# A change to a kernel

A Trainium2 kernel in raw Bass for eight cores. Each change is traced through the code before it is run; then its result is given, and at the end why.

## The inputs

From the reference program:

~~~python
kernel_name = 'mk_seq_postln_d1_jaxref_1024_ce3937'
def setup_inputs(seed: int = 0):
    np.random.seed(seed)
    _w = jnp.asarray
    def _L0_attn_setup():
        import jax, jax.numpy as jnp
        import numpy as np
        HEADS = 16
        NUM_CHUNKS = 8
        key = jax.random.key(seed)
        ks = jax.random.split(key, 6)
        B, T, C = (4, 4096, 1024)
        s = 1.0 / np.sqrt(C)
        x = jax.random.normal(ks[0], (B, T, C), jnp.float32)
        Wqkv = jax.random.normal(ks[1], (3 * C, C), jnp.float32) * s
        Wout = jax.random.normal(ks[2], (C, C), jnp.float32) * s
        bout = jnp.zeros((C,), jnp.float32)
        Wl1 = jax.random.normal(ks[3], (64, 1), jnp.float32)
        bl1 = jnp.zeros((64,), jnp.float32)
        Wl2 = jax.random.normal(ks[4], (HEADS, 64), jnp.float32) * 0.125
        bl2 = jnp.zeros((HEADS,), jnp.float32)
        return dict(x=x, Wqkv=Wqkv, Wout=Wout, bout=bout, Wl1=Wl1, bl1=bl1, Wl2=Wl2, bl2=bl2)
    _L0_attn_in = _L0_attn_setup()
    def _L0_ffn_setup():
        import jax, jax.numpy as jnp
        import numpy as np
        E = 8
        key = jax.random.key(seed)
        k0, k1, k2, k3 = jax.random.split(key, 4)
        B, S, H, F = (4, 4096, 1024, 4096)
        x = jax.random.normal(k0, (B, S, H), jnp.float32)
        Wr = jax.random.normal(k1, (E, H), jnp.float32) * 0.02
        W1 = jax.random.normal(k2, (E, H, F), jnp.float32) * 0.02
        b1 = jnp.zeros((E, F), jnp.float32)
        W2 = jax.random.normal(k3, (E, F, H), jnp.float32) * 0.02
        b2 = jnp.zeros((E, H), jnp.float32)
        return {'x': x, 'Wr': Wr, 'W1': W1, 'b1': b1, 'W2': W2, 'b2': b2}
    _L0_ffn_in = _L0_ffn_setup()
    _d = {
        "L0_attn_x": _L0_attn_in["x"],
        "L0_attn_Wqkv": _L0_attn_in["Wqkv"],
        "L0_attn_Wout": _L0_attn_in["Wout"],
        "L0_attn_bout": _L0_attn_in["bout"],
        "L0_attn_Wl1": _L0_attn_in["Wl1"],
        "L0_attn_bl1": _L0_attn_in["bl1"],
        "L0_attn_Wl2": _L0_attn_in["Wl2"],
        "L0_attn_bl2": _L0_attn_in["bl2"],
        "L0_ffn_Wr": _L0_ffn_in["Wr"],
        "L0_ffn_W1": _L0_ffn_in["W1"],
        "L0_ffn_b1": _L0_ffn_in["b1"],
        "L0_ffn_W2": _L0_ffn_in["W2"],
        "L0_ffn_b2": _L0_ffn_in["b2"],
    }
    _x0 = _d["L0_attn_x"]
    _d["L0_attn_x"] = jax.random.normal(jax.random.fold_in(jax.random.key(seed), 1), (8, 2048, 1024), dtype=_x0.dtype)
    del _x0
    return _d
~~~

## The kernel

This version passes the check below. Parts that the changes do not touch are left out, as marked.

~~~python
import numpy as np
import ml_dtypes
import concourse.bass as bass
import concourse.mybir as mybir
from concourse.bass_utils import run_bass_kernel_spmd
F32 = mybir.dt.float32
BF16 = mybir.dt.bfloat16
I32 = mybir.dt.int32
AF = mybir.ActivationFunctionType
ALU = mybir.AluOpType
AX = mybir.AxisListType
T = 2048
C = 1024
H = 16
FF = 4096
NE = 8
EPS = 1e-5
MAGIC = 0x5F1FFFF9
K1 = 0.703952253
K2 = 2.38924456
NP = 32
NU = 64
NT = 16
HS = 70
SEM_NAMES = (
    "cst", "lc", "c_id", "bout_in", "b2_in", "pos", "iota", "logpos", "h1", "small",
    "lam_mm", "lam", "lam0", "lsplit", "c_sel",
    "tr_mm", "tr_out", "b6_mm", "b6_out", "b7_mm", "b7_out", "sc_mm", "av_mm", "av_out",
    "mx", "ex", "rc", "psc", "xb", "bn", "mv", "lnv", "rs", "nw", "nrm", "nrmb",
    "h_mm", "gelu", "y_mm", "z2", "rt_mm", "rt_sb", "rtt_mm", "rsm", "rex", "p7", "nmr",
    "x1id", "xb2", "bn2", "mv2", "lnv2", "rs2", "nrm2",
) + tuple(f"wq{j}" for j in range(8)) + tuple(f"wk{j}" for j in range(8)) \
  + tuple(f"wv{n}" for n in range(4)) + tuple(f"wo{n}" for n in range(4)) \
  + tuple(f"xt{b}{n}" for b in range(2) for n in range(4)) \
  + tuple(f"lam_in{i}" for i in range(4)) \
  + tuple(f"xr_in{i}" for i in range(6)) + tuple(f"z_st{i}" for i in range(6)) \
  + tuple(f"w1img{i}" for i in range(4)) + tuple(f"w2img{i}" for i in range(8)) \
  + tuple(f"w1_in{i}" for i in range(4)) + tuple(f"w2_in{i}" for i in range(8)) \
  + tuple(f"x1_in{i}" for i in range(2)) + tuple(f"out{i}" for i in range(4))
WO_HS = [23 + 2 * w for w in range(16)] + [57, 59, 61, 63, 64, 65, 66, 67]
WO_BY_HS = {i: w for w, i in enumerate(WO_HS)}
# ... lines 42 to 45 left out
SLOT = [(t + 2) % 6 for t in range(NT)]
TURN = [SLOT[:t].count(SLOT[t]) for t in range(NT)]
def x_chunk_at(i):
    s, r = divmod(i - 2, 16)
    return (s + 1, r // 2) if 1 <= s <= 2 and r in (0, 2, 4, 6) else None
TR_USERS = []
B6_USERS = []
B7_USERS = []
for i in range(HS):
    g, odd = divmod(i, 2)
    if i >= 6:
        TR_USERS.append(("t", i - 6))
    if not odd:
        if g < NP:
            B6_USERS.append(("q", g))
            B7_USERS += [("l", g), ("k", g)]
    else:
        if g == 0:
            B6_USERS.append(("v", 0))
        if g + 1 < NP:
            B6_USERS.append(("v", g + 1))
    if i in WO_BY_HS:
        B7_USERS.append(("wo", WO_BY_HS[i]))
# ... lines 69 to 72 left out
TR_AT = {b: n + 1 for n, b in enumerate(TR_USERS)}
B6_AT = {b: n + 1 for n, b in enumerate(B6_USERS)}
B7_AT = {b: n + 1 for n, b in enumerate(B7_USERS)}
def build_nc():
    nc = bass.Bass("TRN2", target_bir_lowering=False, dynamic_dma_scratch_size=16384)
    x_d = nc.dram_tensor("x", [T, C], F32, kind="ExternalInput")
    xt_d = nc.dram_tensor("xt", [4, 128, 4096], F32, kind="ExternalInput")
    wqk_d = nc.dram_tensor("wqk", [16, 128, 1024], F32, kind="ExternalInput")
    wv_d = nc.dram_tensor("wv", [4, 128, 2048], F32, kind="ExternalInput")
    wo_d = nc.dram_tensor("wo", [4, 128, 2048], F32, kind="ExternalInput")
    bout_d = nc.dram_tensor("bout", [C], F32, kind="ExternalInput")
    cst_d = nc.dram_tensor("cst", [128, 160], F32, kind="ExternalInput")
    lc_d = nc.dram_tensor("lc", [128, 88], F32, kind="ExternalInput")
    w1_d = nc.dram_tensor("w1", [C, FF], F32, kind="ExternalInput")
    w2_d = nc.dram_tensor("w2", [FF, C], F32, kind="ExternalInput")
    b2_d = nc.dram_tensor("b2", [C], F32, kind="ExternalInput")
    out_d = nc.dram_tensor("out", [T, C], F32, kind="ExternalOutput")
    w1img_d = nc.dram_tensor("w1img", [128, 32768], BF16, kind="Internal")
    w2img_d = nc.dram_tensor("w2img", [128, 32768], BF16, kind="Internal")
    z1_d = nc.dram_tensor("z1d", [T, C], F32, kind="Internal")
    sel_np = np.zeros((64, 8, 2, 64), dtype=ml_dtypes.bfloat16)
    for j in range(48):
        sel_np[j, (j % 16) // 2, j % 2, :] = 1.0
    sel_d = nc.inline_tensor(sel_np.reshape(64, 1024), name="csel")
    ident_bf_d = nc.inline_tensor(np.eye(128, dtype=ml_dtypes.bfloat16), name="cidbf")
    A = nc.alloc_sbuf_tensor
    at = nc.alloc_sbuf_tensor_at
    identbf = A("identbf", [128, 128], BF16)
# ... lines 101 to 109 left out
    lnt = A("lnt", [128, 4], F32)
    posb = A("posb", [128, 8], F32)
# ... lines 112 to 115 left out
    lsc = A("lsc", [128, 512], F32)
    x1T = A("x1T", [128, 16384], BF16)
    w1f = A("w1f", [128, 8192], BF16)
    wqkvT = A("wqkvT", [128, 24576], BF16)
    hT = A("hT", [128, 16384], BF16)
    w2sb = A("w2sb", [128, 32768], BF16)
    bbc = A("bbc", [128, 1024], F32)
    xres = A("xres", [128, 2048], F32)
    a_x1T = nc.lookup_mloc(x1T).addr
# ... lines 125 to 127 left out
    a_w2 = nc.lookup_mloc(w2sb).addr
    w1r = at("w1r", [128, 24576], BF16, offset=a_wq)
    xT = at("xT", [128, 8192], BF16, offset=a_h)
# ... lines 131 to 133 left out
    pex = at("pex", [128, 4096], BF16, offset=a_w2)
    pts = at("pts", [128, 2048], BF16, offset=a_w2 + 8192)
    lams = at("lams", [128, 1024], F32, offset=a_w2 + 12288)
    lamq = at("lamq", [64, 2048], BF16, offset=a_w2 + 20480)
    sel = at("sel", [64, 1024], BF16, offset=a_w2 + 24576)
    x1bf = at("x1bf", [128, 2048], BF16, offset=a_w2 + 28672)
    woT = at("woT", [128, 8192], BF16, offset=a_w2 + 32768)
    aoT = at("aoT", [128, 8192], BF16, offset=a_w2 + 49152)
    xring = at("xring", [128, 4096], F32, offset=a_w1f)
    h1 = at("h1", [64, 2048], F32, offset=a_x1T)
    lamrow = at("lamrow", [16, 2048], F32, offset=a_x1T + 8192)
    iota = at("iota_sb", [64, 512], F32, offset=a_x1T + 16384)
    lc = at("lc_sb", [128, 88], F32, offset=a_x1T + 18432)
    lhi = at("lhi", [16, 2048], BF16, offset=a_x1T + 20480)
    lmid = at("lmid", [16, 2048], BF16, offset=a_x1T + 24576)
    llo = at("llo", [16, 2048], BF16, offset=a_x1T + 28672)
    wl1col, bl1col, bl2col = lc[0:64, 16:17], lc[0:64, 17:18], lc[0:16, 18:19]
    identf = cst[:, 32:160]
    sc_ps = nc.alloc_psum_tensor("sc_ps", [128, 2048], F32)
    tr_ps = nc.alloc_psum_tensor("tr_ps", [128, 1024], BF16)
    av_ps = nc.alloc_psum_tensor("av_ps", [128, 512], F32)
    b6_ps = nc.alloc_psum_tensor("b6_ps", [128, 512], F32)
    b7_ps = nc.alloc_psum_tensor("b7_ps", [128, 512], F32)
    y_ps = (tr_ps[:, :].bitcast(F32), av_ps[:, :], b6_ps[:, :], b7_ps[:, :])
    sem = {s: nc.alloc_semaphore(name=s) for s in SEM_NAMES}
    def ap(t, row, np_, p0, c0, *dims):
        return bass.AP(t, p0 * row + c0, [[row, np_], *[list(d) for d in dims]])
    def xa(t, jh=None):
        buf, o = (xring, SLOT[t] * 1024) if SLOT[t] < 4 else (xres, (SLOT[t] - 4) * 1024)
        if jh is None:
            return buf[:, o:o + 1024]
        return buf[:, o + jh * 512:o + jh * 512 + 512]
    def xf(t, jh=None):
        o = (t % 2) * 1024
        if jh is None:
            return xres[:, o:o + 1024]
        return xres[:, o + jh * 512:o + jh * 512 + 512]
    def rows(d, t):
        return bass.AP(d, t * 128 * 1024, [[1024, 128], [1, 1024]])
    def w1_at(f, cc):
        fb, f8 = divmod(f, 8)
        if fb == 3:
            return w1f[:, cc * 1024 + f8 * 128:cc * 1024 + f8 * 128 + 128]
        o = fb * 8192 + cc * 1024 + f8 * 128
        return w1r[:, o:o + 128]
    W2_PLACE = (0, 1, 2, 4, 5, 6, 7, 3)
    def w2_at(f, jh):
        o = W2_PLACE[f // 4] * 4096 + (f % 4) * 1024 + jh * 512
        return w2sb[:, o:o + 512]
    def sync_program(e):
        e.dma_start(cst[:, :], cst_d.ap()).then_inc(sem["cst"], 16)
        e.dma_start(identbf[:, :], ident_bf_d.ap()).then_inc(sem["c_id"], 16)
        e.dma_start(sel[:, :], sel_d.ap()).then_inc(sem["c_sel"], 16)
        e.wait_ge(sem["lam0"], 1)
        for s in range(4):
            e.wait_ge(sem["lsplit"], 4 * s + 4)
            for n, part in enumerate((lhi, lmid, llo)):
                e.dma_start(ap(lamq, 2048, 16, 16 * n, s * 512, (1, 512)),
                            ap(part, 2048, 16, 0, s * 512, (1, 512))).then_inc(sem[f"lam_in{s}"], 16)
        e.dma_start(bbc[:, :], bass.AP(bout_d, 0, [[0, 128], [1, 1024]])).then_inc(sem["bout_in"], 16)
        for step in range(36):
            if 5 <= step < 11:
                e.wait_ge(sem["b7_out"], B7_AT[("k", step)])
                xa_load(e, step - 5)
            if step in Z1_STEP:
                z1_store(e, Z1_STEP[step])
            if step - 3 in Z1_STEP and Z1_STEP[step - 3] + 6 < NT:
                xa_load(e, Z1_STEP[step - 3] + 6)
            if step == 31:
                e.wait_ge(sem["b6_mm"], B6_AT[("v", 31)])
                e.wait_ge(sem["b7_mm"], B7_AT[("k", 31)])
                for fb in range(3):
                    e.wait_ge(sem[f"w1img{fb}"], 128)
                    e.dma_start(w1r[:, fb * 8192:fb * 8192 + 8192],
                                bass.AP(w1img_d, fb * 8192, [[32768, 128], [1, 8192]])).then_inc(sem[f"w1_in{fb}"], 16)
        for t in range(11, 14):
            z1_store(e, t)
        e.wait_ge(sem["nrmb"], 2)
        for t in range(10, 14):
            e.wait_ge(sem[f"z_st{SLOT[t]}"], 16 * (TURN[t] + 1))
        e.wait_ge(sem["w1img3"], 128)
        e.dma_start(w1f[:, :], bass.AP(w1img_d, 3 * 8192, [[32768, 128], [1, 8192]])).then_inc(sem["w1_in3"], 16)
        z1_store(e, 14)
        e.wait_ge(sem["b7_mm"], B7_AT[("wo", 31)])
        for n in range(3, 7):
            w2_load(e, n)
        z1_store(e, 15)
        e.wait_ge(sem["xb"], 16)
        e.dma_start(bbc[:, :], bass.AP(b2_d, 0, [[0, 128], [1, 1024]])).then_inc(sem["b2_in"], 16)
        e.wait_ge(sem["tr_mm"], TR_AT[("x1", 15)])
        w2_load(e, 7)
        for t in range(2):
            e.wait_ge(sem["nrmb"], 3 + t)
            e.wait_ge(sem[f"z_st{SLOT[14 + t]}"], 16 * (TURN[14 + t] + 1))
            e.dma_start(xf(t), rows(z1_d, t)).then_inc(sem[f"x1_in{t}"], 16)
        for t in range(NT):
            for jh in range(2):
                e.wait_ge(sem["nrm2"], 2 * t + jh + 1)
                e.dma_start(bass.AP(out_d, t * 128 * 1024 + jh * 512, [[1024, 128], [1, 512]]),
                            xf(t, jh)).then_inc(sem[f"out{2 * (t % 2) + jh}"], 16)
            if t + 2 < NT:
                e.wait_ge(sem[f"out{2 * (t % 2)}"], 16 * (t // 2 + 1))
                e.wait_ge(sem[f"out{2 * (t % 2) + 1}"], 16 * (t // 2 + 1))
                e.dma_start(xf(t), rows(z1_d, t + 2)).then_inc(sem[f"x1_in{t % 2}"], 16)
        for n in range(4):
            e.wait_ge(sem[f"out{n}"], 128)
        e.nop()
    def z1_store(e, t):
        e.wait_ge(sem["b7_out"], B7_AT[("wo", 2 * t + 1)])
        e.dma_start(rows(z1_d, t), xa(t)).then_inc(sem[f"z_st{SLOT[t]}"], 16)
    def xa_load(e, t):
        if t >= 6:
            e.wait_ge(sem["nrm"], t - 5)
            e.wait_ge(sem[f"z_st{SLOT[t]}"], 16 * TURN[t])
        e.dma_start(xa(t), rows(x_d, t)).then_inc(sem[f"xr_in{SLOT[t]}"], 16)
    def w2_load(e, n):
        e.wait_ge(sem[f"w2img{n}"], 64)
        e.dma_start(w2sb[:, W2_PLACE[n] * 4096:W2_PLACE[n] * 4096 + 4096],
                    bass.AP(w2img_d, n * 4096, [[32768, 128], [1, 4096]])).then_inc(sem[f"w2_in{n}"], 16)
    def xt_load(e, s, n):
        o = (s % 2) * 4096 + n * 1024
        e.dma_start(xT[:, o:o + 1024], bass.AP(xt_d, s * 128 * 4096 + n * 1024, [[4096, 128], [1, 1024]])).then_inc(
            sem[f"xt{s % 2}{n}"], 16)
    def wq_load(e, j):
        e.dma_start(wqkvT[:, j * 1024:j * 1024 + 1024], bass.AP(wqk_d, j * 128 * 1024, [[1024, 128], [1, 1024]])).then_inc(
            sem[f"wq{j}"], 16)
    def wk_load(e, j):
        e.dma_start(wqkvT[:, (8 + j) * 1024:(8 + j) * 1024 + 1024],
                    bass.AP(wqk_d, (8 + j) * 128 * 1024, [[1024, 128], [1, 1024]])).then_inc(sem[f"wk{j}"], 16)
    def wv_load(e, n):
        e.dma_start(wqkvT[:, 16384 + n * 2048:16384 + n * 2048 + 2048],
                    bass.AP(wv_d, n * 128 * 2048, [[2048, 128], [1, 2048]])).then_inc(sem[f"wv{n}"], 16)
    def wo_load(e, n):
        e.dma_start(woT[:, n * 2048:n * 2048 + 2048],
                    bass.AP(wo_d, n * 128 * 2048, [[2048, 128], [1, 2048]])).then_inc(sem[f"wo{n}"], 16)
    def gpsimd_program(e):
        wq_load(e, 0)
        e.iota(iota[:, :], [[1, 512]], base=0, channel_multiplier=0,
               allow_small_or_imprecise_dtypes=True).then_inc(sem["iota"], 1)
        for n in range(4):
            xt_load(e, 0, n)
        wk_load(e, 0)
        wv_load(e, 0)
        wq_load(e, 1)
        wk_load(e, 1)
        wv_load(e, 1)
        for j in range(2, 4):
            wq_load(e, j)
            wk_load(e, j)
        wv_load(e, 2)
        wv_load(e, 3)
        for j in range(4, 8):
            wq_load(e, j)
            wk_load(e, j)
        for n in range(4):
            xt_load(e, 1, n)
        for n in range(4):
            wo_load(e, n)
        for i in range(HS):
            g, odd = divmod(i, 2)
            u = i - 4
            if x_chunk_at(i) is not None:
                s, n = x_chunk_at(i)
                if n == 0:
                    e.wait_ge(sem["b6_mm"], B6_AT[("q", 8 * (s - 2) + 7)])
                    e.wait_ge(sem["b7_mm"], B7_AT[("k", 8 * (s - 2) + 7)])
                xt_load(e, s, n)
            if i in LN1_BY_HS:
                nmr_1(e, LN1_BY_HS[i])
            if 14 <= i < 66:
                image_dma(e, i - 14)
            if 0 <= u < NU:
                e.wait_ge(sem["rc"], u + 1)
                for j in range(4):
                    q = pex[:, (u % 4) * 1024 + j * 256:(u % 4) * 1024 + j * 256 + 256]
                    k = e.tensor_scalar(q, q, rr[:, (u % 2) * 4 + j:(u % 2) * 4 + j + 1], 1.0, ALU.mult, ALU.mult)
                k.then_inc(sem["psc"], 1)
            if i >= 17 and i % 4 == 1:
                add_bout(e, (i - 17) // 4)
        for t in range(14, 16):
            add_bout(e, t)
        e.wait_ge(sem["b7_out"], B7_AT[("k", 31)])
        e.wait_ge(sem["tr_mm"], TR_AT[("t", 63)])
        e.wait_ge(sem["av_mm"], 32)
        for f in range(12):
            e.dma_start(w2sb[:, f * 1024:f * 1024 + 1024],
                        bass.AP(w2_d, f * 128 * C, [[C, 128], [1, 1024]])).then_inc(sem[f"w2_in{f // 4}"], 16)
        for t in range(12, 16):
            nmr_1(e, t)
    def nmr_1(e, t):
        if t < 12:
            e.wait_ge(sem["rs"], t + 1)
        else:
            e.wait_ge(sem["nw"], 9 * (t - 11))
        e.tensor_scalar(nmr[:, t:t + 1], mv[:, 2 * t:2 * t + 1], rstd[:, t:t + 1], -1.0, ALU.mult, ALU.mult).then_inc(sem["nmr"], 1)
    def image_dma(e, n):
        if n < 32:
            fb, cc = divmod(n, 8)
            e.dma_start(bass.AP(w1img_d, fb * 8192 + cc * 1024, [[32768, 128], [1, 1024]]),
                        bass.AP(w1_d, cc * 128 * FF + fb * 1024, [[FF, 128], [1, 1024]])).then_inc(sem[f"w1img{fb}"], 16)
        else:
            f = n - 20
            e.dma_start(bass.AP(w2img_d, f * 1024, [[32768, 128], [1, 1024]]),
                        bass.AP(w2_d, f * 128 * C, [[C, 128], [1, 1024]])).then_inc(sem[f"w2img{f // 4}"], 16)
    def add_bout(e, t):
        if t == 0:
            e.wait_ge(sem["bout_in"], 16)
        e.wait_ge(sem[f"xr_in{SLOT[t]}"], 16 * (TURN[t] + 1))
        e.tensor_tensor(xa(t), xa(t), bbc[:, :], ALU.add).then_inc(sem["xb"], 1)
    def tensor_program(e):
        def mm(out, lhsT, rhs, start, stop):
            return e.matmul(out, lhsT, rhs, start=start, stop=stop, skip_group_check=True)
        def tr_bank(unit):
            if TR_AT[unit] > 1:
                e.wait_ge(sem["tr_out"], TR_AT[unit] - 1)
        def b6_bank(unit):
            if B6_AT[unit] > 1:
                e.wait_ge(sem["b6_out"], B6_AT[unit] - 1)
        def b7_bank(unit):
            if B7_AT[unit] > 1:
                e.wait_ge(sem["b7_out"], B7_AT[unit] - 1)
        def eight(dst, src):
            for cc in range(8):
                i = e.transpose(dst[:, cc * 128:cc * 128 + 128], src(cc), identbf[:, :])
            return i
        def x1_transpose(t):
            tr_bank(("x1", t))
            if t < 12:
                e.wait_ge(sem["nrm"], t + 1)
            else:
                e.wait_ge(sem["nrmb"], t - 11)
            o = (t % 2) * 1024
            eight(tr_ps, lambda cc: x1bf[:, o + cc * 128:o + cc * 128 + 128]).then_inc(sem["tr_mm"], 1)
        def xt_ready(s, n):
            e.wait_ge(sem[f"xt{s % 2}{n}"], 16 * (s // 2 + 1))
        def xT_at(s, cc, c0, n):
            o = (s % 2) * 4096 + cc * 512 + c0
            return xT[:, o:o + n]
        def q_unit(g):
            s, p = divmod(g, 8)
            b6_bank(("q", g))
            if s == 0:
                e.wait_ge(sem[f"wq{p}"], 16)
            for cc in range(8):
                if p == 0 and cc % 2 == 0:
                    xt_ready(s, cc // 2)
                i = mm(b6_ps[:, :], wqkvT[:, p * 1024 + cc * 128:p * 1024 + cc * 128 + 128], xT_at(s, cc, 0, 512), cc == 0, cc == 7)
            i.then_inc(sem["b6_mm"], 1)
        def k_unit(g):
            s, p = divmod(g, 8)
            b7_bank(("k", g))
            if s == 0:
                e.wait_ge(sem[f"wk{p}"], 16)
            for cc in range(8):
                o = (8 + p) * 1024 + cc * 128
                i = mm(b7_ps[:, :], wqkvT[:, o:o + 128], xT_at(s, cc, 0, 512), cc == 0, cc == 7)
            i.then_inc(sem["b7_mm"], 1)
        def v_unit(m):
            s, r = divmod(m, 8)
            hv, tt = divmod(r, 4)
            b6_bank(("v", m))
            if m < 4:
                a, half = divmod(m, 2)
                e.wait_ge(sem[f"wv{a}"], 16)
                for t2 in range(2):
                    for cc in range(8):
                        o = 16384 + a * 2048 + cc * 256
                        i = mm(b6_ps[:, t2 * 256:t2 * 256 + 256], xT_at(0, cc, (2 * half + t2) * 128, 128),
                               wqkvT[:, o:o + 256], cc == 0, cc == 7)
            else:
                for cc in range(8):
                    if s and r == 0 and cc % 2 == 0:
                        xt_ready(s, cc // 2)
                    if m == 4 and cc % 4 == 0:
                        e.wait_ge(sem[f"wv{2 + cc // 4}"], 16)
                    wv = ap(wqkvT, 24576, 128, 0, 16384 + cc * 256, (2048, 2), (1, 256)) if hv == 0 else \
                        wqkvT[:, 20480 + cc * 512:20480 + cc * 512 + 512]
                    i = mm(b6_ps[:, :], xT_at(s, cc, tt * 128, 128), wv, cc == 0, cc == 7)
            i.then_inc(sem["b6_mm"], 1)
        def wo_unit(w):
            s, r = divmod(w, 8)
            tt, jh = divmod(r, 2)
            b7_bank(("wo", w))
            if r == 0:
                e.wait_ge(sem["av_out"], 8 * s + 8)
            for cc in range(8):
                if w < 2 and cc % 4 == 0:
                    e.wait_ge(sem[f"wo{2 * jh + cc // 4}"], 16)
                o = (s % 2) * 4096 + cc * 512 + tt * 128
                i = mm(b7_ps[:, :], aoT[:, o:o + 128], woT[:, jh * 4096 + cc * 512:jh * 4096 + cc * 512 + 512], cc == 0, cc == 7)
            i.then_inc(sem["b7_mm"], 1)
        def score_unit(u):
            g, c = divmod(u, 2)
            e.wait_ge(sem["b6_out"], B6_AT[("q", g)])
            e.wait_ge(sem["b7_out"], B7_AT[("k", g)])
            if u >= 2:
                e.wait_ge(sem["ex"], u - 1)
            else:
                e.wait_ge(sem["lam"], 4)
            o = (g % 4) * 512 + c * 256
            for qb in range(2):
                for hh in range(2):
                    i = mm(sc_ps[:, (u % 2) * 1024 + hh * 512 + qb * 256:(u % 2) * 1024 + hh * 512 + qb * 256 + 256],
                           ap(qT, 2048, 64, 64 * hh, o + qb * 128, (1, 128)),
                           ap(kT, 2048, 64, 64 * hh, o, (1, 256)), True, True)
            i.then_inc(sem["sc_mm"], 1)
        def p_transpose(u):
            tr_bank(("t", u))
            e.wait_ge(sem["psc"], u + 1)
            if u == 0:
                e.wait_ge(sem["c_id"], 16)
            for hh in range(2):
                for kb in range(2):
                    for qb in range(2):
                        o = (u % 4) * 1024 + (hh * 2 + qb) * 256 + kb * 128
                        d = (hh * 2 + kb) * 256 + qb * 128
                        i = e.transpose(tr_ps[:, d:d + 128], pex[:, o:o + 128], identbf[:, :])
            i.then_inc(sem["tr_mm"], 1)
        def av_pair(g):
            n = g // 4
            e.wait_ge(sem["tr_out"], TR_AT[("t", 2 * g + 1)])
            if g:
                e.wait_ge(sem["av_out"], g)
            e.wait_ge(sem["b6_out"], B6_AT[("v", 4 * n + 3 if n else 2 * (g // 2) + 1)])
            for c in range(2):
                for kb in range(2):
                    for hh in range(2):
# ... lines 461 to 479 left out
        def y_unit(gi, tt, jh):
            n = 8 * gi + 2 * tt + jh
            if n >= 4:
                e.wait_ge(sem["z2"], n - 3)
            elif n == 2:
                e.wait_ge(sem["rsm"], 2)
            for f in range(32):
                if n < 2 and f % 4 == 0:
                    e.wait_ge(sem[f"w2_in{f // 4}"], 64 if f < 12 else 16)
                if tt == 0 and jh == 0:
                    e.wait_ge(sem["gelu"], 32 * gi + f + 1)
                i = mm(y_ps[n % 4], hT[:, f * 512 + tt * 128:f * 512 + tt * 128 + 128], w2_at(f, jh), f == 0, f == 31)
                if n == 0 and f == 15:
                    router_back()
            i.then_inc(sem["y_mm"], 1)
        def router_scores():
            e.wait_ge(sem["tr_out"], TR_AT[("x1", 15)])
            e.wait_ge(sem["b7_out"], B7_AT[("wo", 31)])
# ... lines 498 to 503 left out
        def router_back():
            e.wait_ge(sem["rt_sb"], 1)
            e.wait_ge(sem["cst"], 16)
            for tt in range(4):
                i = e.transpose(b6_ps[:, tt * 128:tt * 128 + 128], lsc[:, tt * 128:tt * 128 + 128], identf)
            i.then_inc(sem["rtt_mm"], 1)
        def lam_unit(s):
            e.wait_ge(sem["h1"], s + 1)
            i = mm(ap(sc_ps, 2048, 16, 0, s * 512, (1, 512)), lc[0:64, 0:16], h1[:, s * 512:s * 512 + 512], True, True)
            i.then_inc(sem["lam_mm"], 1)
        def lam_rows(g):
            s, p = divmod(g, 8)
            b7_bank(("l", g))
            if g == 0:
                e.wait_ge(sem["c_sel"], 16)
            if p == 0:
                e.wait_ge(sem[f"lam_in{s}"], 48)
            mm(b7_ps[:, :], sel[:, p * 128:p * 128 + 128], lamq[:, s * 512:s * 512 + 512], True, True).then_inc(sem["b7_mm"], 1)
        e.wait_ge(sem["lc"], 16)
        e.wait_ge(sem["h1"], 1)
        lam_unit(0)
        for i in range(HS):
            g, odd = divmod(i, 2)
            u = i - 4
            if 0 <= u < NU:
                score_unit(u)
            if not odd and 0 < g < NP:
                lam_rows(g)
            if not odd and g < NP:
                q_unit(g)
            if odd:
                if g == 0:
                    v_unit(0)
                if g + 1 < NP:
                    v_unit(g + 1)
            if 0 <= u - 2 < NU:
                p_transpose(u - 2)
            if not odd:
                if g == 0:
                    lam_unit(1)
                    lam_unit(2)
                    lam_unit(3)
                    lam_rows(0)
                if g < NP:
                    k_unit(g)
            if i in WO_BY_HS:
                wo_unit(WO_BY_HS[i])
            if 0 <= u - 2 < NU and (u - 2) % 2:
# ... lines 552 to 575 left out
                    y_unit(gi, tt, jh)
    def scalar_program(e):
        e.dma_start(lc[:, :], lc_d.ap()).then_inc(sem["lc"], 16)
        e.wait_ge(sem["pos"], 2)
        e.wait_ge(sem["iota"], 1)
        e.activation(h1[:, 0:512], iota[:, :], AF.Ln, bias=posb[0:64, 0:1], scale=1.0).then_inc(sem["logpos"], 1)
        e.wait_ge(sem["lc"], 16)
        e.wait_ge(sem["logpos"], 1)
        e.activation(h1[:, 0:512], h1[:, 0:512], AF.Relu, bias=bl1col, scale=wl1col).then_inc(sem["h1"], 1)
        for s in range(1, 4):
            e.activation(h1[:, s * 512:s * 512 + 512], iota[:, :], AF.Ln, bias=posb[0:64, s:s + 1], scale=1.0).then_inc(sem["logpos"], 1)
        e.wait_ge(sem["logpos"], 4)
        for s in range(1, 4):
            e.activation(h1[:, s * 512:s * 512 + 512], h1[:, s * 512:s * 512 + 512], AF.Relu,
                         bias=bl1col, scale=wl1col).then_inc(sem["h1"], 1)
        for s in range(4):
            e.wait_ge(sem["lam_mm"], s + 1)
            e.activation(lamrow[:, s * 512:s * 512 + 512], ap(sc_ps, 2048, 16, 0, s * 512, (1, 512)), AF.Sigmoid,
                         bias=bl2col, scale=1.0).then_inc(sem["lam"], 1)
            if s == 0:
                q_out(e, 0)
        lam_out(e, 0)
        for i in range(HS):
            g, odd = divmod(i, 2)
            u = i - 4
# ... lines 601 to 646 left out
    def rstd_rows(e, t):
        e.wait_ge(sem["mv"], t + 1)
        e.activation(lnt[:, 2:3], mv[:, 2 * t + 1:2 * t + 2], AF.Ln, bias=posb[:, 4:5], scale=1.0).then_inc(sem["lnv"], 1)
        e.wait_ge(sem["lnv"], t + 1)
        e.activation(rstd[:, t:t + 1], lnt[:, 2:3], AF.Exp, scale=-0.5).then_inc(sem["rs"], 1)
    def ln1_act(e, t):
        e.wait_ge(sem["nmr"], t + 1)
        if t >= 2:
            e.wait_ge(sem["tr_mm"], TR_AT[("x1", t - 2)])
        e.activation(x1bf[:, (t % 2) * 1024:(t % 2) * 1024 + 1024], xa(t), AF.Identity, bias=nmr[:, t:t + 1],
                     scale=rstd[:, t:t + 1]).then_inc(sem["nrm"], 1)
    def rstd_out(e, t):
        e.wait_ge(sem["mv2"], t + 1)
        e.activation(lnt[:, 2:3], mv2[:, (t % 2) * 2 + 1:(t % 2) * 2 + 2], AF.Ln, bias=posb[:, 4:5], scale=1.0).then_inc(sem["lnv2"], 1)
        e.wait_ge(sem["lnv2"], t - 11)
        e.activation(rs2[:, t % 2:t % 2 + 1], lnt[:, 2:3], AF.Exp, scale=-0.5).then_inc(sem["rs2"], 1)
# ... lines 663 to 674 left out
    def exp_part(e, u, j):
        b = (u % 2) * 4 + j
        return e.activation(pex[:, (u % 4) * 1024 + j * 256:(u % 4) * 1024 + j * 256 + 256],
                            sc_ps[:, (u % 2) * 1024 + j * 256:(u % 2) * 1024 + j * 256 + 256], AF.Exp,
                            bias=nm[:, b:b + 1], scale=1.0, accum_out=sm[:, b:b + 1])
    def lam_out(e, g):
        e.wait_ge(sem["b7_mm"], B7_AT[("l", g)])
        if g >= 2:
            e.wait_ge(sem["b7_out"], B7_AT[("k", g - 2)])
        e.copy(lams[:, (g % 2) * 512:(g % 2) * 512 + 512], b7_ps[:, :]).then_inc(sem["b7_out"], 1)
    def q_out(e, g):
        e.wait_ge(sem["b6_mm"], B6_AT[("q", g)])
        if g >= 4:
            e.wait_ge(sem["sc_mm"], 2 * (g - 4) + 2)
        e.mul(qT[:, (g % 4) * 512:(g % 4) * 512 + 512], b6_ps[:, :], 0.125).then_inc(sem["b6_out"], 1)
    def v_out(e, m):
        n, tt = divmod(m, 4)
        e.wait_ge(sem["b6_mm"], B6_AT[("v", m)])
        if n >= 2 and tt == 0:
            e.wait_ge(sem["av_mm"], 4 * (n - 2) + 4)
        if m < 4:
            a, half = divmod(m, 2)
            e.copy(ap(vtok, 4096, 128, 0, half * 1024 + a * 256, (512, 2), (1, 256)),
                   ap(b6_ps, 512, 128, 0, 0, (256, 2), (1, 256))).then_inc(sem["b6_out"], 1)
        else:
            o = (n % 2) * 2048 + tt * 512
            e.copy(vtok[:, o:o + 512], b6_ps[:, :]).then_inc(sem["b6_out"], 1)
    def av_out(e, g):
        s, p = divmod(g, 8)
        e.wait_ge(sem["av_mm"], g + 1)
        if s >= 2 and p == 0:
            e.wait_ge(sem["b7_mm"], B7_AT[("wo", 8 * (s - 2) + 7)])
        o = (s % 2) * 4096 + p * 512
        e.copy(aoT[:, o:o + 512], av_ps[:, :]).then_inc(sem["av_out"], 1)
    def x1_rows(e, t):
        e.wait_ge(sem[f"x1_in{t % 2}"], 16 * (t // 2 + 1))
        e.activation(xf(t), xf(t), AF.Identity, bias=nmr[:, t:t + 1], scale=rstd[:, t:t + 1]).then_inc(sem["x1id"], 1)
    def vector_program(e):
        for s in range(4):
            k = e.memset(posb[:, s:s + 1], 512.0 * s + 1.0)
        k.then_inc(sem["pos"], 1)
        e.memset(posb[:, 4:5], EPS)
        e.memset(lsc[:, :], 0.0).then_inc(sem["pos"], 1)
        e.memset(lamq[:, :], 0.0).then_inc(sem["lam0"], 1)
        e.wait_ge(sem["lc"], 16)
        e.tensor_copy(wrT[:, :], lc[:, 24:88]).then_inc(sem["small"], 1)
        lam_split(e, 0)
        for i in range(HS):
            g, odd = divmod(i, 2)
            u = i - 4
            if 0 <= u < NU:
                e.wait_ge(sem["sc_mm"], u + 1)
                e.tensor_reduce(nm[:, (u % 2) * 4:(u % 2) * 4 + 4],
                                ap(sc_ps, 2048, 128, 0, (u % 2) * 1024, (256, 4), (1, 256)),
                                AX.X, ALU.max, negate=True).then_inc(sem["mx"], 1)
            if 0 <= u - 2 < NU:
                v = u - 2
                e.wait_ge(sem["tr_mm"], TR_AT[("t", v)])
                if v >= 2:
                    e.wait_ge(sem["av_mm"], v // 2)
                e.tensor_copy(pts[:, (v % 2) * 1024:(v % 2) * 1024 + 1024], tr_ps[:, :]).then_inc(sem["tr_out"], 1)
            if not odd:
                if g < NP:
                    k_out(e, g)
                if g == 0:
                    for s in range(1, 4):
                        lam_split(e, s)
            if i in WO_BY_HS:
                z1_half(e, WO_BY_HS[i])
            if 0 <= u < NU:
                e.wait_ge(sem["ex"], u + 1)
                if u >= 2:
                    e.wait_ge(sem["psc"], u - 1)
                e.reciprocal(rr[:, (u % 2) * 4:(u % 2) * 4 + 4], sm[:, (u % 2) * 4:(u % 2) * 4 + 4]).then_inc(sem["rc"], 1)
            if i in WO_BY_HS:
                z1_stats(e, WO_BY_HS[i])
            if i in X1_BY_HS:
                x1_out(e, X1_BY_HS[i])
        for w in range(24, 32):
            z1_half(e, w)
            z1_stats(e, w)
            if w == 24:
                x1_out(e, 11)
            if w % 2:
                ln1_rows(e, w // 2)
            if w % 2 and w > 25:
                x1_out(e, w // 2 - 1)
        x1_out(e, 15)
        router_out(e)
        for t in range(NT):
            ln2_tile(e, t)
    def eight_of(t):
        return t[:, :].rearrange("p (a b) -> p a b", a=8)
    def lam_split(e, s):
        o = s * 512
        row, hi, mid, lo = (t[:, o:o + 512] for t in (lamrow, lhi, lmid, llo))
        e.wait_ge(sem["lam"], s + 1)
        e.tensor_copy(hi, row).then_inc(sem["lsplit"], 1)
        e.wait_ge(sem["lsplit"], 4 * s + 1)
        e.tensor_tensor(row, row, hi, ALU.subtract).then_inc(sem["lsplit"], 1)
        e.wait_ge(sem["lsplit"], 4 * s + 2)
        e.tensor_copy(mid, row).then_inc(sem["lsplit"], 1)
        e.wait_ge(sem["lsplit"], 4 * s + 3)
        e.tensor_tensor(lo, row, mid, ALU.subtract).then_inc(sem["lsplit"], 1)
    def k_out(e, g):
        e.wait_ge(sem["b7_mm"], B7_AT[("k", g)])
        e.wait_ge(sem["b7_out"], B7_AT[("l", g)])
        if g >= 4:
            e.wait_ge(sem["sc_mm"], 2 * (g - 4) + 2)
        e.tensor_tensor(kT[:, (g % 4) * 512:(g % 4) * 512 + 512], b7_ps[:, :], lams[:, (g % 2) * 512:(g % 2) * 512 + 512],
                        ALU.mult).then_inc(sem["b7_out"], 1)
    def z1_half(e, w):
        t, jh = divmod(w, 2)
        e.wait_ge(sem["b7_mm"], B7_AT[("wo", w)])
        e.wait_ge(sem["xb"], t + 1)
        e.tensor_tensor(xa(t, jh), b7_ps[:, :], xa(t, jh), ALU.add).then_inc(sem["b7_out"], 1)
    def z1_stats(e, w):
        t, jh = divmod(w, 2)
        e.wait_ge(sem["b7_out"], B7_AT[("wo", w)])
        if t:
            e.wait_ge(sem["mv"], t)
        e.bn_stats(bns[:, jh * 6:jh * 6 + 6], xa(t, jh)).then_inc(sem["bn"], 1)
        if jh:
            e.wait_ge(sem["bn"], w + 1)
            e.bn_aggr(mv[:, 2 * t:2 * t + 2], bns[:, 0:12]).then_inc(sem["mv"], 1)
# ... lines 800 to 813 left out
    def ln1_rows(e, t):
        e.wait_ge(sem["mv"], t + 1)
        rsqrt(e, 9 * (t - 12), mv[:, 2 * t + 1:2 * t + 2], rstd[:, t:t + 1])
        e.wait_ge(sem["nw"], 9 * (t - 12) + 9)
        e.wait_ge(sem["tr_mm"], TR_AT[("x1", t - 2)])
        e.tensor_scalar(x1bf[:, (t % 2) * 1024:(t % 2) * 1024 + 1024], xa(t), mv[:, 2 * t:2 * t + 1], rstd[:, t:t + 1],
                        ALU.subtract, ALU.mult).then_inc(sem["nrmb"], 1)
    def x1_out(e, t):
        s, tt = divmod(t, 4)
        e.wait_ge(sem["tr_mm"], TR_AT[("x1", t)])
        e.tensor_copy(ap(x1T, 16384, 128, 0, s * 4096 + tt * 128, (512, 8), (1, 128)), eight_of(tr_ps)).then_inc(sem["tr_out"], 1)
# ... lines 825 to 871 left out
        def _(eng):
            tensor_program(eng)
        @block.vector
        def _(eng):
            vector_program(eng)
        @block.scalar
        def _(eng):
            scalar_program(eng)
        @block.gpsimd
        def _(eng):
            gpsimd_program(eng)
        @block.sync
        def _(eng):
            sync_program(eng)
    return nc
_NC_CACHE = None
# ... lines 888 to 926 left out
~~~

## The check

Each version is built for the chip and then run in the instruction-level simulator with its race detector on. The run must end, and the outputs must be finite and agree with the reference within bounds. A version can fail by a data race, a semaphore race, a deadlock, NaN or inf, wrong values, a read of memory that it has not written, or a refusal by the build. The simulator fills memory that was never written with NaN and refuses most reads of bytes that still belong to an earlier tile. The race detector takes semaphore waits and drains, with what follows from them, as order. Queue order serves between TensorE's matmuls and transposes, except in the row-tile case below; on another engine it does not order a compute instruction's write after an earlier compute instruction's read, whatever the distance. It also counts as data races, when nothing orders them, two engines on one PSUM bank and 32-partition quadrant, reads included; two matmuls from different row tiles of one tiling mode into one bank and quadrant; and two Pool instructions in which different Q7 cores both read or both write the same 16 partitions, the cores being counted from each operand's start partition. A wait on an engine's compute instruction covers its earlier compute instructions. Most reads of SBUF or PSUM bytes last written under another tensor's name are refused, padding included.

## Change 1, to the kernel above

~~~diff
--- before.py
+++ after.py
@@ -24,7 +24,7 @@
 HS = 70
 SEM_NAMES = (
     "cst", "lc", "c_id", "bout_in", "b2_in", "pos", "iota", "logpos", "h1", "small",
-    "lam_mm", "lam", "lam0", "lsplit", "c_sel",
+    "lam_mm", "lam", "lam0", "lsplit", "c_sel", "warm", "x0c", "l0_mm", "l0_out", "v1_mm", "v1_out",
     "tr_mm", "tr_out", "b6_mm", "b6_out", "b7_mm", "b7_out", "sc_mm", "av_mm", "av_out",
     "mx", "ex", "rc", "psc", "xb", "bn", "mv", "lnv", "rs", "nw", "nrm", "nrmb",
     "h_mm", "gelu", "y_mm", "z2", "rt_mm", "rt_sb", "rtt_mm", "rsm", "rex", "p7", "nmr",
@@ -32,7 +32,7 @@
 ) + tuple(f"wq{j}" for j in range(8)) + tuple(f"wk{j}" for j in range(8)) \
   + tuple(f"wv{n}" for n in range(4)) + tuple(f"wo{n}" for n in range(4)) \
   + tuple(f"xt{b}{n}" for b in range(2) for n in range(4)) \
-  + tuple(f"lam_in{i}" for i in range(4)) \
+  + tuple(f"xs{n}" for n in range(4)) \
   + tuple(f"xr_in{i}" for i in range(6)) + tuple(f"z_st{i}" for i in range(6)) \
   + tuple(f"w1img{i}" for i in range(4)) + tuple(f"w2img{i}" for i in range(8)) \
   + tuple(f"w1_in{i}" for i in range(4)) + tuple(f"w2_in{i}" for i in range(8)) \
@@ -58,11 +58,11 @@
     if not odd:
         if g < NP:
             B6_USERS.append(("q", g))
-            B7_USERS += [("l", g), ("k", g)]
+            B7_USERS += [("l", g), ("k", g)] if g else [("k", g)]
     else:
         if g == 0:
             B6_USERS.append(("v", 0))
-        if g + 1 < NP:
+        if 0 < g < NP - 1:
             B6_USERS.append(("v", g + 1))
     if i in WO_BY_HS:
         B7_USERS.append(("wo", WO_BY_HS[i]))
@@ -90,10 +90,11 @@
     w1img_d = nc.dram_tensor("w1img", [128, 32768], BF16, kind="Internal")
     w2img_d = nc.dram_tensor("w2img", [128, 32768], BF16, kind="Internal")
     z1_d = nc.dram_tensor("z1d", [T, C], F32, kind="Internal")
-    sel_np = np.zeros((64, 8, 2, 64), dtype=ml_dtypes.bfloat16)
-    for j in range(48):
-        sel_np[j, (j % 16) // 2, j % 2, :] = 1.0
-    sel_d = nc.inline_tensor(sel_np.reshape(64, 1024), name="csel")
+    sel_np = np.zeros((128, 8, 2, 64), dtype=ml_dtypes.bfloat16)
+    for h in range(16):
+        for part in range(3):
+            sel_np[32 * part + h, h // 2, h % 2, :] = 1.0
+    sel_d = nc.inline_tensor(sel_np.reshape(128, 1024), name="csel")
     ident_bf_d = nc.inline_tensor(np.eye(128, dtype=ml_dtypes.bfloat16), name="cidbf")
     A = nc.alloc_sbuf_tensor
     at = nc.alloc_sbuf_tensor_at
@@ -134,8 +135,8 @@
     pex = at("pex", [128, 4096], BF16, offset=a_w2)
     pts = at("pts", [128, 2048], BF16, offset=a_w2 + 8192)
     lams = at("lams", [128, 1024], F32, offset=a_w2 + 12288)
-    lamq = at("lamq", [64, 2048], BF16, offset=a_w2 + 20480)
-    sel = at("sel", [64, 1024], BF16, offset=a_w2 + 24576)
+    lamq = at("lamq", [128, 2048], BF16, offset=a_w2 + 20480)
+    sel = at("sel", [128, 1024], BF16, offset=a_w2 + 24576)
     x1bf = at("x1bf", [128, 2048], BF16, offset=a_w2 + 28672)
     woT = at("woT", [128, 8192], BF16, offset=a_w2 + 32768)
     aoT = at("aoT", [128, 8192], BF16, offset=a_w2 + 49152)
@@ -144,9 +145,7 @@
     lamrow = at("lamrow", [16, 2048], F32, offset=a_x1T + 8192)
     iota = at("iota_sb", [64, 512], F32, offset=a_x1T + 16384)
     lc = at("lc_sb", [128, 88], F32, offset=a_x1T + 18432)
-    lhi = at("lhi", [16, 2048], BF16, offset=a_x1T + 20480)
     lmid = at("lmid", [16, 2048], BF16, offset=a_x1T + 24576)
-    llo = at("llo", [16, 2048], BF16, offset=a_x1T + 28672)
     wl1col, bl1col, bl2col = lc[0:64, 16:17], lc[0:64, 17:18], lc[0:16, 18:19]
     identf = cst[:, 32:160]
     sc_ps = nc.alloc_psum_tensor("sc_ps", [128, 2048], F32)
@@ -181,17 +180,16 @@
         o = W2_PLACE[f // 4] * 4096 + (f % 4) * 1024 + jh * 512
         return w2sb[:, o:o + 512]
     def sync_program(e):
+        for n in range(4):
+            e.dma_start(xring[:, n * 1024:n * 1024 + 1024],
+                        bass.AP(xt_d, n * 1024, [[4096, 128], [1, 1024]])).then_inc(sem[f"xs{n}"], 16)
+        e.dma_start(sel[:, :], sel_d.ap()).then_inc(sem["c_sel"], 16)
+        e.dma_start(identbf[:, :], ident_bf_d.ap()).then_inc(sem["c_id"], 16)
         e.dma_start(cst[:, :], cst_d.ap()).then_inc(sem["cst"], 16)
-        e.dma_start(identbf[:, :], ident_bf_d.ap()).then_inc(sem["c_id"], 16)
-        e.dma_start(sel[:, :], sel_d.ap()).then_inc(sem["c_sel"], 16)
-        e.wait_ge(sem["lam0"], 1)
-        for s in range(4):
-            e.wait_ge(sem["lsplit"], 4 * s + 4)
-            for n, part in enumerate((lhi, lmid, llo)):
-                e.dma_start(ap(lamq, 2048, 16, 16 * n, s * 512, (1, 512)),
-                            ap(part, 2048, 16, 0, s * 512, (1, 512))).then_inc(sem[f"lam_in{s}"], 16)
-        e.dma_start(bbc[:, :], bass.AP(bout_d, 0, [[0, 128], [1, 1024]])).then_inc(sem["bout_in"], 16)
         for step in range(36):
+            if step == 5:
+                e.wait_ge(sem["x0c"], 4)
+                e.dma_start(bbc[:, :], bass.AP(bout_d, 0, [[0, 128], [1, 1024]])).then_inc(sem["bout_in"], 16)
             if 5 <= step < 11:
                 e.wait_ge(sem["b7_out"], B7_AT[("k", step)])
                 xa_load(e, step - 5)
@@ -267,11 +265,9 @@
         e.dma_start(woT[:, n * 2048:n * 2048 + 2048],
                     bass.AP(wo_d, n * 128 * 2048, [[2048, 128], [1, 2048]])).then_inc(sem[f"wo{n}"], 16)
     def gpsimd_program(e):
-        wq_load(e, 0)
         e.iota(iota[:, :], [[1, 512]], base=0, channel_multiplier=0,
                allow_small_or_imprecise_dtypes=True).then_inc(sem["iota"], 1)
-        for n in range(4):
-            xt_load(e, 0, n)
+        wq_load(e, 0)
         wk_load(e, 0)
         wv_load(e, 0)
         wq_load(e, 1)
@@ -365,7 +361,7 @@
             o = (t % 2) * 1024
             eight(tr_ps, lambda cc: x1bf[:, o + cc * 128:o + cc * 128 + 128]).then_inc(sem["tr_mm"], 1)
         def xt_ready(s, n):
-            e.wait_ge(sem[f"xt{s % 2}{n}"], 16 * (s // 2 + 1))
+            e.wait_ge(sem[f"xt{s % 2}{n}"], 16 * (s // 2 + s % 2))
         def xT_at(s, cc, c0, n):
             o = (s % 2) * 4096 + cc * 512 + c0
             return xT[:, o:o + n]
@@ -375,10 +371,33 @@
             if s == 0:
                 e.wait_ge(sem[f"wq{p}"], 16)
             for cc in range(8):
-                if p == 0 and cc % 2 == 0:
+                if s and p == 0 and cc % 2 == 0:
                     xt_ready(s, cc // 2)
                 i = mm(b6_ps[:, :], wqkvT[:, p * 1024 + cc * 128:p * 1024 + cc * 128 + 128], xT_at(s, cc, 0, 512), cc == 0, cc == 7)
             i.then_inc(sem["b6_mm"], 1)
+        def warm_up():
+            e.wait_ge(sem["warm"], 1)
+            for _ in range(12):
+                mm(av_ps[:, :], pex[:, 512:640], pex[:, 0:512], True, True)
+        def first_qk():
+            e.wait_ge(sem["wq0"], 16)
+            for n in range(4):
+                e.wait_ge(sem["x0c"], n + 1)
+                for cc in (2 * n, 2 * n + 1):
+                    i = mm(b6_ps[:, :], wqkvT[:, cc * 128:cc * 128 + 128], xT_at(0, cc, 0, 512), cc == 0, cc == 7)
+                if n == 0:
+                    e.wait_ge(sem["wk0"], 16)
+                if n == 3:
+                    i.then_inc(sem["b6_mm"], 1)
+                for cc in (2 * n, 2 * n + 1):
+                    i = mm(b7_ps[:, :], wqkvT[:, 8192 + cc * 128:8192 + cc * 128 + 128], xT_at(0, cc, 0, 512), cc == 0, cc == 7)
+                if n == 3:
+                    i.then_inc(sem["b7_mm"], 1)
+                if n < 3:
+                    lam_unit(n + 1)
+            e.wait_ge(sem["c_sel"], 16)
+            e.wait_ge(sem["lsplit"], 5)
+            mm(av_ps[:, :], sel[:, 0:128], lamq[:, 0:512], True, True).then_inc(sem["l0_mm"], 1)
         def k_unit(g):
             s, p = divmod(g, 8)
             b7_bank(("k", g))
@@ -391,14 +410,16 @@
         def v_unit(m):
             s, r = divmod(m, 8)
             hv, tt = divmod(r, 4)
-            b6_bank(("v", m))
+            if m != 1:
+                b6_bank(("v", m))
             if m < 4:
+                bank = y_ps[0] if m == 1 else b6_ps
                 a, half = divmod(m, 2)
                 e.wait_ge(sem[f"wv{a}"], 16)
                 for t2 in range(2):
                     for cc in range(8):
                         o = 16384 + a * 2048 + cc * 256
-                        i = mm(b6_ps[:, t2 * 256:t2 * 256 + 256], xT_at(0, cc, (2 * half + t2) * 128, 128),
+                        i = mm(bank[:, t2 * 256:t2 * 256 + 256], xT_at(0, cc, (2 * half + t2) * 128, 128),
                                wqkvT[:, o:o + 256], cc == 0, cc == 7)
             else:
                 for cc in range(8):
@@ -409,7 +430,7 @@
                     wv = ap(wqkvT, 24576, 128, 0, 16384 + cc * 256, (2048, 2), (1, 256)) if hv == 0 else \
                         wqkvT[:, 20480 + cc * 512:20480 + cc * 512 + 512]
                     i = mm(b6_ps[:, :], xT_at(s, cc, tt * 128, 128), wv, cc == 0, cc == 7)
-            i.then_inc(sem["b6_mm"], 1)
+            i.then_inc(sem["v1_mm" if m == 1 else "b6_mm"], 1)
         def wo_unit(w):
             s, r = divmod(w, 8)
             tt, jh = divmod(r, 2)
@@ -441,6 +462,7 @@
             tr_bank(("t", u))
             e.wait_ge(sem["psc"], u + 1)
             if u == 0:
+                e.wait_ge(sem["v1_out"], 1)
                 e.wait_ge(sem["c_id"], 16)
             for hh in range(2):
                 for kb in range(2):
@@ -454,7 +476,7 @@
             e.wait_ge(sem["tr_out"], TR_AT[("t", 2 * g + 1)])
             if g:
                 e.wait_ge(sem["av_out"], g)
-            e.wait_ge(sem["b6_out"], B6_AT[("v", 4 * n + 3 if n else 2 * (g // 2) + 1)])
+            e.wait_ge(sem["b6_out"], B6_AT[("v", 4 * n + 3 if n else 3 * (g // 2))])
             for c in range(2):
                 for kb in range(2):
                     for hh in range(2):
@@ -514,14 +536,13 @@
         def lam_rows(g):
             s, p = divmod(g, 8)
             b7_bank(("l", g))
-            if g == 0:
-                e.wait_ge(sem["c_sel"], 16)
             if p == 0:
-                e.wait_ge(sem[f"lam_in{s}"], 48)
+                e.wait_ge(sem["lsplit"], 5 * s + 5)
             mm(b7_ps[:, :], sel[:, p * 128:p * 128 + 128], lamq[:, s * 512:s * 512 + 512], True, True).then_inc(sem["b7_mm"], 1)
+        warm_up()
         e.wait_ge(sem["lc"], 16)
-        e.wait_ge(sem["h1"], 1)
         lam_unit(0)
+        first_qk()
         for i in range(HS):
             g, odd = divmod(i, 2)
             u = i - 4
@@ -529,7 +550,7 @@
                 score_unit(u)
             if not odd and 0 < g < NP:
                 lam_rows(g)
-            if not odd and g < NP:
+            if not odd and 0 < g < NP:
                 q_unit(g)
             if odd:
                 if g == 0:
@@ -538,14 +559,8 @@
                     v_unit(g + 1)
             if 0 <= u - 2 < NU:
                 p_transpose(u - 2)
-            if not odd:
-                if g == 0:
-                    lam_unit(1)
-                    lam_unit(2)
-                    lam_unit(3)
-                    lam_rows(0)
-                if g < NP:
-                    k_unit(g)
+            if not odd and 0 < g < NP:
+                k_unit(g)
             if i in WO_BY_HS:
                 wo_unit(WO_BY_HS[i])
             if 0 <= u - 2 < NU and (u - 2) % 2:
@@ -576,7 +591,8 @@
                     y_unit(gi, tt, jh)
     def scalar_program(e):
         e.dma_start(lc[:, :], lc_d.ap()).then_inc(sem["lc"], 16)
-        e.wait_ge(sem["pos"], 2)
+        e.wait_ge(sem["pos"], 1)
+        e.activation(lnt[:, 2:3], posb[:, 4:5], AF.Ln)
         e.wait_ge(sem["iota"], 1)
         e.activation(h1[:, 0:512], iota[:, :], AF.Ln, bias=posb[0:64, 0:1], scale=1.0).then_inc(sem["logpos"], 1)
         e.wait_ge(sem["lc"], 16)
@@ -592,9 +608,9 @@
             e.wait_ge(sem["lam_mm"], s + 1)
             e.activation(lamrow[:, s * 512:s * 512 + 512], ap(sc_ps, 2048, 16, 0, s * 512, (1, 512)), AF.Sigmoid,
                          bias=bl2col, scale=1.0).then_inc(sem["lam"], 1)
-            if s == 0:
-                q_out(e, 0)
-        lam_out(e, 0)
+        q_out(e, 0)
+        e.wait_ge(sem["l0_mm"], 1)
+        e.copy(lams[:, 0:512], av_ps[:, :]).then_inc(sem["l0_out"], 1)
         for i in range(HS):
             g, odd = divmod(i, 2)
             u = i - 4
@@ -689,13 +705,17 @@
         e.mul(qT[:, (g % 4) * 512:(g % 4) * 512 + 512], b6_ps[:, :], 0.125).then_inc(sem["b6_out"], 1)
     def v_out(e, m):
         n, tt = divmod(m, 4)
-        e.wait_ge(sem["b6_mm"], B6_AT[("v", m)])
+        if m == 1:
+            e.wait_ge(sem["v1_mm"], 1)
+        else:
+            e.wait_ge(sem["b6_mm"], B6_AT[("v", m)])
         if n >= 2 and tt == 0:
             e.wait_ge(sem["av_mm"], 4 * (n - 2) + 4)
         if m < 4:
             a, half = divmod(m, 2)
             e.copy(ap(vtok, 4096, 128, 0, half * 1024 + a * 256, (512, 2), (1, 256)),
-                   ap(b6_ps, 512, 128, 0, 0, (256, 2), (1, 256))).then_inc(sem["b6_out"], 1)
+                   (y_ps[0] if m == 1 else b6_ps[:, :]).rearrange("p (a b) -> p a b", a=2)).then_inc(
+                sem["v1_out" if m == 1 else "b6_out"], 1)
         else:
             o = (n % 2) * 2048 + tt * 512
             e.copy(vtok[:, o:o + 512], b6_ps[:, :]).then_inc(sem["b6_out"], 1)
@@ -710,14 +730,17 @@
         e.wait_ge(sem[f"x1_in{t % 2}"], 16 * (t // 2 + 1))
         e.activation(xf(t), xf(t), AF.Identity, bias=nmr[:, t:t + 1], scale=rstd[:, t:t + 1]).then_inc(sem["x1id"], 1)
     def vector_program(e):
+        e.memset(pex[:, 0:640], 0.0).then_inc(sem["warm"], 1)
         for s in range(4):
-            k = e.memset(posb[:, s:s + 1], 512.0 * s + 1.0)
-        k.then_inc(sem["pos"], 1)
-        e.memset(posb[:, 4:5], EPS)
-        e.memset(lsc[:, :], 0.0).then_inc(sem["pos"], 1)
-        e.memset(lamq[:, :], 0.0).then_inc(sem["lam0"], 1)
+            e.memset(posb[:, s:s + 1], 512.0 * s + 1.0)
+        e.memset(posb[:, 4:5], EPS).then_inc(sem["pos"], 1)
+        e.memset(lamq[:, :], 0.0)
+        for n in range(4):
+            e.wait_ge(sem[f"xs{n}"], 16)
+            e.tensor_copy(xT[:, n * 1024:n * 1024 + 1024], xring[:, n * 1024:n * 1024 + 1024]).then_inc(sem["x0c"], 1)
         e.wait_ge(sem["lc"], 16)
         e.tensor_copy(wrT[:, :], lc[:, 24:88]).then_inc(sem["small"], 1)
+        e.memset(lsc[:, :], 0.0)
         lam_split(e, 0)
         for i in range(HS):
             g, odd = divmod(i, 2)
@@ -736,9 +759,8 @@
             if not odd:
                 if g < NP:
                     k_out(e, g)
-                if g == 0:
-                    for s in range(1, 4):
-                        lam_split(e, s)
+            elif g < 3:
+                lam_split(e, g + 1)
             if i in WO_BY_HS:
                 z1_half(e, WO_BY_HS[i])
             if 0 <= u < NU:
@@ -767,18 +789,23 @@
         return t[:, :].rearrange("p (a b) -> p a b", a=8)
     def lam_split(e, s):
         o = s * 512
-        row, hi, mid, lo = (t[:, o:o + 512] for t in (lamrow, lhi, lmid, llo))
+        row, mid = lamrow[:, o:o + 512], lmid[:, o:o + 512]
+        hi, mid_q, lo_q = (lamq[32 * n:32 * n + 16, o:o + 512] for n in range(3))
         e.wait_ge(sem["lam"], s + 1)
         e.tensor_copy(hi, row).then_inc(sem["lsplit"], 1)
-        e.wait_ge(sem["lsplit"], 4 * s + 1)
+        e.wait_ge(sem["lsplit"], 5 * s + 1)
         e.tensor_tensor(row, row, hi, ALU.subtract).then_inc(sem["lsplit"], 1)
-        e.wait_ge(sem["lsplit"], 4 * s + 2)
+        e.wait_ge(sem["lsplit"], 5 * s + 2)
         e.tensor_copy(mid, row).then_inc(sem["lsplit"], 1)
-        e.wait_ge(sem["lsplit"], 4 * s + 3)
-        e.tensor_tensor(lo, row, mid, ALU.subtract).then_inc(sem["lsplit"], 1)
+        e.tensor_copy(mid_q, row).then_inc(sem["lsplit"], 1)
+        e.wait_ge(sem["lsplit"], 5 * s + 3)
+        e.tensor_tensor(lo_q, row, mid, ALU.subtract).then_inc(sem["lsplit"], 1)
     def k_out(e, g):
         e.wait_ge(sem["b7_mm"], B7_AT[("k", g)])
-        e.wait_ge(sem["b7_out"], B7_AT[("l", g)])
+        if g:
+            e.wait_ge(sem["b7_out"], B7_AT[("l", g)])
+        else:
+            e.wait_ge(sem["l0_out"], 1)
         if g >= 4:
             e.wait_ge(sem["sc_mm"], 2 * (g - 4) + 2)
         e.tensor_tensor(kT[:, (g % 4) * 512:(g % 4) * 512 + 512], b7_ps[:, :], lams[:, (g % 2) * 512:(g % 2) * 512 + 512],
~~~

### Trace

1. Hunks in order.
 - `SEM_NAMES`: adds `warm`, `x0c`, `l0_mm`, `l0_out`, `v1_mm`, `v1_out`, `xs0..3`; drops `lam_in0..3`.
 - `B6_USERS` loses `("v",1)`; `B7_USERS` loses `("l",0)`.
 - `sel` and `lamq` grow to 128 partitions, with the three parts at rows 0, 32, 64; `lhi` and `llo` go.
 - Sync loads x chunk 0 as F32 into `xring`; the bout load moves to step 5; the lam DMAs go.
 - Pool: `iota` first, no `xt_load(e, 0, n)`.
 - PE: new `xt_ready` count, `warm_up`, `first_qk`; v unit 1 goes to `y_ps[0]` (the `tr_ps` bank); new waits in `p_transpose`, `av_pair`, `lam_rows`.
 - ACT: `pos` is 1, a dummy Ln into `lnt`, q 0 after all four sigmoids, `lams` half 0 from `av_ps`, v 1 from `y_ps[0]`.
 - DVE: memsets of `pex` and `lamq`, four copies into `xT`, `lam_split` writing `lamq` directly in five increments, splits 1 to 3 moved to odd half-steps.

2. Chunk 0. Sync writes `xring[:, n*1024:...]` and increments `xs{n}`; DVE waits 16, copies to `xT[:, n*1024:...]` and increments `x0c`. Does the cast copy land where the old load did? The old load wrote the same `xT` columns from the same `xt_d` rows, and `xT_at(0, cc, ...)` reads `cc*512`, so chunk n covers cc 2n and 2n+1, matching `e.wait_ge(sem["x0c"], n + 1)`. It does.

3. `xring` reuse. Tile 0 takes slot 2, inside `xring`. Its load comes after step 5's `e.wait_ge(sem["x0c"], 4)` on the same queue, so the DVE reads are finished. The `bbc` load has its only early reader, `add_bout(0)`, at i = 17 behind `bout_in`. Sync's step 5 waits need only half-steps that do not depend on `bbc`. No cycle.

4. `xt_ready`: `16 * (s // 2 + s % 2)` gives 16 for s=1, 16 for s=2, 32 for s=3. The loads on `xt1n` are s=1 and s=3; on `xt0n`, s=2 alone. Counts match. The s=2 load overwrites chunk 0 after q 7 and k 7; v 7 is issued at i=13 and q 7 at i=14, so the PE wait covers v 7 and also v 1.

5. Bank 6. New order: q0=1, v0=2, q1=3, v2=4, q2=5, v3=6. `first_qk` increments `b6_mm` once on its last q matmul. v 0 waits `b6_out` 1; q 1 waits 2; v 1 increments `v1_mm` instead. The consumer `v_out(1)` increments `v1_out`, so `b6_out` stays aligned. The printed lookups of `("v", ...)` use 3, 31, 0 or 4n+3, none of which is 1.

6. Bank 7. k0=1, l1=2, k1=3. `k_out(0)` makes `b7_out` 1; l 1 waits 1, `lam_out(1)` makes 2, `k_out(1)` waits 2. ACT and DVE both increment it, but each waits for a matmul that waited for the previous value, so no increment is exchangeable. `("l", 0)` has no printed user left: `k_out(0)` takes `l0_out`.

7. `av_ps`. Warm-up writes it, then the l0 matmul, both PE. ACT copies after `l0_mm`. Can `av_pair(0)` overwrite before that copy? It waits `tr_out` for t 1, incremented by DVE after `k_out(0)`, which waited `l0_out`. Closed. The body of `av_pair` is partly left out.

8. v 1 in the `tr_ps` bank. Nothing touches that bank earlier; the first transpose is `p_transpose(0)`, which waits `v1_out`. The F32 view belongs to the same tensor, so no foreign name is read. Each 256-column half accumulates wholly before the next start; the PSUM page of the Trainium skill says a `first_mm` clears bits and not data, so the finished half survives. Pairs 0 and 1 of `av_pair` wait v 0 and inherit v 1 through `p_transpose(0)`; pairs 2 and 3 wait v 3, which follows v 2. Covered.

9. `pex`. DVE memsets columns 0:640; PE reads 512:640 and 0:512 after `warm`, all written. Does the first exp overwrite while PE reads? An exp of u=0 needs scores, which PE issues after the warm-up matmuls; DVE's `sc_mm` wait covers those and `mx` carries it on. The ACT wait line is left out, but its input is the score bank.

10. Start-up cycle. PE: `warm`, `lc`, `h1` 1, lam 0, `wq0`, `x0c` 1, q and k pieces, lam 1, 2, 3, then `lsplit` 5. DVE: `xs`, `lc`, then `lam` 1, the split. ACT: sigmoids wait `lam_mm` 1 to 4; lam 3 is issued at n=2, before q 0 ends; then q 0, then `l0_mm`. Each waits on something already possible. `score_unit(0)` waits `lam` 4, so the ACT reads of `sc_ps` precede it; `sc_ps` columns s*512 are separate banks.

11. `lam_split`. Increments per s: hi 1, row 2, mid 3, mid_q 4, lo_q 5. Waits 5s+1, 5s+2, 5s+3 order each read after its write; `lo_q` needs `mid`, which is number 3. Both inputs of each `tensor_tensor` start at partition 0, and outputs start at 0, 32, 64. `mid_q` and `mid` round the same `row`. PE waits 5 for s=0 and 5s+5 at p=0, i.e. 10, 15, 20 at g=8, 16, 24; splits 1, 2, 3 are issued at i=1, 3, 5. Rows of `sel` outside the three groups are zero and all of `lamq` was memset, so K=128 adds nothing and reads no NaN.

12. `e.memset(lamq[:, :], 0.0)` has no increment, and `hi` for s=0 writes the same bytes on the same engine. Is that write after write ordered? `lam` 1 comes from lam 0, which precedes any `x0c` wait, so no semaphore chain covers the memset. The stated rule denies queue order on this engine to a write after a read; here both are writes, with four 1024-column copies, the `wrT` copy and an `lsc` memset between. The VectorE page says a next op that is held starts only after the pipe empties, yet warns that this is no visibility fence. For s=1 to 3 the chain through lam 1 and `x0c` 1 covers the memset. This point stays a small risk for s=0, not a demonstrated race.

13. ACT dummy Ln. `pos` now rides on the last `posb` memset, covering the other four. `lnt[:, 2:3]` is rewritten only by `rstd_rows` and `rstd_out`, behind `mv` or `mv2`, long after PE has waited on later ACT increments. `lsc`'s memset lost its increment, but its printed reader, `router_back`, comes at the FFN, behind many later DVE increments. The ACT router lines are left out.

14. WAR at `x1T`. `lamrow` and `lmid` are read by DVE in splits up to i=5, and `lc` in the `wrT` copy before them; `x1_out` rewrites those bytes after transposes whose PE chain waited on later DVE increments such as `tr_out`. Ordered.

15. Weighing: counts, banks, deadlock order and first writers agree everywhere printed. The riskiest new access is the `hi` write over the `lamq` memset, same-engine write after write; PE's read of both is closed by `e.wait_ge(sem["lsplit"], 5)`. The forecast is a pass, with a data race there as the main alternative.

Verdict before the run: it passes the check (chance of passing: 76 in 100).

### Result

The version failed with a data race.

~~~text
RaceCondition: Single-core race (core 0)
WRITE(lamq_51) without proper synchronization with prior op WRITE(lamq_51) which is DVE instruction #7, but this WRITE is only synchronized with DVE instructions through #6.
Prior Instruction I-5400 : DVE Memset out=[dt.bfloat16@lamq_51_set:[[2048, 128], [1, 2048]]] mode=Const constant=0 
Current Instruction I-5413 : DVE TensorCopy out=[dt.bfloat16@lamq_51_set:[[2048, 16], [1, 512]]] in=[dt.float32@lamrow_58_set:[[2048, 16], [1, 512]]]  update:S[lsplit]++1
~~~

## Trying a fix

Step 12 found it: DVE #7, I-5400, is the `lamq` memset, and I-5413 is `hi` for s=0. The `lam` wait reaches DVE only through #6, the `pos` increment. A wait for `x0c` 4 covers #7, because the copies follow the memset.

~~~diff
--- before.py
+++ after.py
@@ -742,4 +742,5 @@
         e.tensor_copy(wrT[:, :], lc[:, 24:88]).then_inc(sem["small"], 1)
         e.memset(lsc[:, :], 0.0)
+        e.wait_ge(sem["x0c"], 4)
         lam_split(e, 0)
         for i in range(HS):
~~~

All four `x0c` increments come from earlier DVE copies behind the memset, so the wait orders every `lamq` write of the splits after #7 and cannot deadlock or change a count. The later splits inherit it. What remains is a second fault in the moved banks, the dropped `lsc` increment or the left-out lines, which the early stop may have hidden; the printed chains look closed. Chance of passing: 85 in 100.

The patched version passed the check.

The run confirms that the added `e.wait_ge(sem["x0c"], 4)` closes the reported pair and that no second fault shows under this check; the patched version was not run on a chip. It cures the fault and keeps the whole change. `x0c` 1 would already cover #7, so waiting for 4 also holds the first split until all four copies are done. A wait for `small` 1 there would serve too.

## Why change 1 failed

The deciding rule is the check's: only waits and drains, with what follows from them, count as order; queue order serves between TensorE's matmuls and transposes, except in the row-tile case.

In the earlier kernel sync waited for `lam0` before its DMAs wrote `lamq`, and the splits wrote `lhi`, `lmid`, `llo`.

On a chip harm is unlikely (not run): six DVE instructions lie between. The VectorE page of the Trainium skill measures stale reads, not write after write.

The trace in hindsight. Step 12 found the pair and the missing chain: "`lam` 1 comes from lam 0, which precedes any `x0c` wait, so no semaphore chain covers the memset." It then went wrong by treating the rule about a write after a read as the whole of the checker's rule, and called the pair "a small risk for s=0, not a demonstrated race". Nothing in the check exempts two DVE writes, however many instructions lie between. What settled it is printed: the first split's last wait before `hi` is for `lam` 1, and that reaches DVE through `warm` and `pos`, whose increments both precede the memset. The memset needs no `then_inc` of its own, since a wait for a later DVE increment covers it. Step 15 carried the mistake into the forecast of a pass: the `lsplit` 5 wait that it cites does order PE's read after the writes, but not the two writes with each other.

Step 12's other claim holds: for s=1 to 3, `lam` 2 onward follows `x0c` 1, which covers the memset. The patched version gives s=0 the same cover through `x0c`. Step 5's list of the `("v", ...)` lookups is incomplete: `v_unit` and `v_out` also look up `("v", m)` for other m. Their guards for m = 1 keep its conclusion true.

To carry over. When a change makes an instruction of an engine other than TensorE write bytes that the same engine wrote earlier, trace a wait or a drain that covers the earlier write; under this check distance on that engine's queue is not order for two writes.
